# A change to a kernel

A Trainium2 kernel in raw Bass. Each change is traced through the code before it is run; then its result is given, and at the end why.

## The inputs

From the reference program:

~~~python
kernel_name = 'mk_flamingo_gated_d2_seqx_r8_62fad8'
~~~

The reference program's inputs, by name, type and shape:

~~~text
x: float32 [128, 64, 128]
ctx_1024: float32 [128, 64, 128]
mask_BxS2_bf0: bool [128, 64]
g_xattn: float32 [2]
g_ffn: float32 [2]
L0_xattn_Wq: float32 [128, 128]
L0_xattn_bq: float32 [128]
L0_xattn_Wk: float32 [128, 128]
L0_xattn_bk: float32 [128]
L0_xattn_Wv: float32 [128, 128]
L0_xattn_bv: float32 [128]
L0_xattn_Wo: float32 [128, 128]
L0_xattn_bo: float32 [128]
L0_ffn_W1: float32 [8, 128, 512]
L0_ffn_b1: float32 [8, 512]
L0_ffn_W2: float32 [8, 512, 128]
L0_ffn_b2: float32 [8, 128]
L0_ffn_Wr: float32 [128, 8]
L0_ffn_br: float32 [8]
L1_xattn_Wq: float32 [128, 128]
L1_xattn_bq: float32 [128]
L1_xattn_Wk: float32 [128, 128]
L1_xattn_bk: float32 [128]
L1_xattn_Wv: float32 [128, 128]
L1_xattn_bv: float32 [128]
L1_xattn_Wo: float32 [128, 128]
L1_xattn_bo: float32 [128]
L1_ffn_sim_matrix: float32 [128, 16]
L1_ffn_gates: float32 [16]
L1_ffn_q_proj: float32 [16, 128, 128]
L1_ffn_k_proj: float32 [16, 128, 128]
L1_ffn_v_proj: float32 [16, 128, 128]
L1_ffn_o_proj: float32 [16, 128, 128]
~~~

## The kernel

This version passes the check below. Parts that the changes do not touch are left out, as marked.

~~~python
from contextlib import ExitStack
import numpy as np
import concourse.bass as bass
from concourse import mybir
ALU = mybir.AluOpType
ACT = mybir.ActivationFunctionType
AX_X = mybir.AxisListType.X
F32 = mybir.dt.float32
F32R = mybir.dt.float32r
BF16 = mybir.dt.bfloat16
I32 = mybir.dt.int32
U32 = mybir.dt.uint32
U8 = mybir.dt.uint8
P = 128
SEQS, LEN, D = 128, 64, 128
N = SEQS * LEN
HEADS, HD = 16, 8
UNIT = 256
# ... lines 19 to 39 left out
    def wait(self):
        self.eng.wait_ge(self.sem, self.unit * self.per_unit + self.n)
# ... lines 42 to 48 left out
def flamingo(nc, a, out):
    ctx = ExitStack()
    with ctx:
# ... lines 52 to 64 left out
        earlier = sb("earlier", [P, P], BF16)
# ... lines 66 to 163 left out
        x3 = [sb(f"x3{b}", [P, 2, D]) for b in range(2)]
# ... lines 165 to 180 left out
        qkv = [sb(f"qkv{t}", [P, 3, D]) for t in range(2)]
# ... lines 182 to 190 left out
        pbT = sb("pbT", [P, UNIT])
# ... lines 192 to 197 left out
        m0 = bank("m0")
# ... lines 199 to 201 left out
        po = bank("po")
        part_bank = ((s_bank[0], s_bank[1], po), (s_bank[2], s_bank[3], tb))
        names = ("vec_ln", "pool_ln", "rstd_ready", "xn_ready", "residual_ready",
                 "xc_in_psum", "xcT_ready", "qk_in_psum", "qk_ready", "v_in_psum", "v_ready", "scores_in_psum",
                 "vec_max", "scores_ready", "exp_ready", "probT_in_psum", "probT_ready", "pv_in_psum",
                 "vec_rden", "heads_ready", "oT_in_psum", "oT_ready", "y_in_psum", "x_mid_ready", "pad_row_ready",
                 "pool_pad", "vec_ln2", "pool_ln2", "rstd2_ready", "xn2_ready", "x1T_in_psum", "x1T_ready",
# ... lines 209 to 218 left out
        dense_used = [sem(f"dense_used_{t}") for t in range(2)]
# ... lines 220 to 223 left out
        fnames = ("nrm_steps", "nrm_ready", "gate_steps", "gate_logits", "wexp_ready", "w_ready",
                  "hn_lo_ready", "oh_lo_ready", "qk1_in_psum", "qk1_ready", "s1_in_psum",
                  "s1_ready", "p1_ready", "vec_s1", "vec_p1", "pn_ready", "pT_in_psum", "pT_ready", "o1_in_psum",
                  "o1_ready", "osum_ready", "res_ready")
# ... lines 228 to 238 left out
        def exists(unit):
            return not isinstance(unit, int) or 0 <= unit < UNITS
        def wait(eng, semaphore, count):
            if not isinstance(count, int) or count > 0:
                eng.wait_ge(semaphore, count)
# ... lines 244 to 342 left out
        def _(g):
# ... lines 344 to 423 left out
            def residual(layer, v, par):
                q = s[layer]
                g.wait_ge(x_loaded[layer][par], (8 + 8 * layer) * (v - par + 2))
                wait(g, q["x_mid_ready"], v - 1)
# ... lines 428 to 463 left out
            def body1(u, par):
# ... lines 465 to 478 left out
                if exists(w):
                    g.wait_ge(q["x1T_ready"], w + 1)
                    g.tensor_tensor(hn_lo[:, :], hnT[:, :], hn_hi[:, :], ALU.subtract)\
                        .then_inc(f["hn_lo_ready"], 1)
                if exists(u - 2):
                    g.wait_ge(f["o1_ready"], u - 1)
# ... lines 485 to 488 left out
                def add(into, cols, part, before, k):
                    g.wait_ge(dense_used[1], part + k + 1)
# ... lines 491 to 496 left out
                if exists(w):
                    for k in range(1, E1):
                        add(qkv[1][:, :, :].rearrange("p c n -> p (c n)"), 3 * D, *tokens_part(w), k)
# ... lines 500 to 502 left out
        def _(act):
# ... lines 504 to 507 left out
            def copy_xcT(q, v):
                if exists(v):
                    act.wait_ge(q["xc_in_psum"], v + 1)
                    wait(act, q["v_in_psum"], v)
                    act.activation(xT[:, :], m0[:, 0:256], ACT.Copy)
                    act.activation(cT[:, :, :, :], bcast(m0[:, 256:512].rearrange("p (s k) -> p s k", s=4), 2, 2),
                                   ACT.Copy).then_inc(q["xcT_ready"], 1)
            def copy_v(q, v, par):
                if exists(v):
                    act.wait_ge(q["v_in_psum"], v + 1)
                    wait(act, q["pv_in_psum"], 4 * v - 4)
                    for half in range(2):
                        rows = slice(64 * half, 64 * half + 64)
                        ins = act.activation(
                            vb[par][rows, :, :, half, 0:HD],
                            m0[rows, :].rearrange("p (s r h d) -> p s r h d", s=4, r=8, h=2)[:, :, :, half, :],
                            ACT.Copy)
                    ins.then_inc(q["v_ready"], 1)
            def exp_quad(q, v, j):
                if exists(v):
                    act.wait_ge(q["scores_ready"], 4 * v + j + 1)
                    act.activation(prob[j][:, :, :, :], prob[j][:, :, :, :], ACT.Exp, scale=SCALE)\
                        .then_inc(q["exp_ready"], 1)
# ... lines 531 to 548 left out
            def copy_pT(q, u, j):
                if exists(u):
                    act.wait_ge(q["probT_in_psum"], 4 * u + j + 1)
                    wait(act, q["pv_in_psum"], 4 * u + j - 1)
                    act.activation(pT[j % 2][:, :, :, :], tb[:, :].rearrange("p (r t n) -> p r t n", r=2, t=2),
                                   ACT.Copy).then_inc(q["probT_ready"], 1)
            def copy_oT(q, u):
                if exists(u):
                    act.wait_ge(q["oT_in_psum"], u + 1)
                    wait(act, q["y_in_psum"], u)
                    act.activation(oT[:, :, :], m0[:, 0:256].rearrange("p (t n) -> p t n", t=2), ACT.Copy)\
                        .then_inc(q["oT_ready"], 1)
            def body0(u, par):
                q = s[0]
                copy_pT(q, u, 0)
                copy_oT(q, u - 1)
                exp_quad(q, u + 1, 0)
                apply_norm(0, u + 2, par)
                copy_pT(q, u, 1)
                if exists(u - 2):
                    act.wait_ge(q["logits_ready"], u - 1)
                    act.activation(ex[:, :, 0:E0], lg[:, :, 0:E0], ACT.Exp).then_inc(q["exp8_ready"], 1)
                copy_xcT(q, u + 2)
                exp_quad(q, u + 1, 1)
                copy_pT(q, u, 2)
                apply_second_norm(0, u - 1, lambda t: xr[1 - par][:, t, 0:D], lambda t: xr[1 - par][:, t, D:2 * D])
                exp_quad(q, u + 1, 2)
                copy_pT(q, u, 3)
                if exists(u - 1):
                    act.wait_ge(q["x1T_in_psum"], u)
                    act.activation(x1T[:, :, :], m0[:, 0:256].rearrange("p (t n) -> p t n", t=2), ACT.Copy)\
                        .then_inc(q["x1T_ready"], 1)
                copy_v(q, u + 2, par)
                exp_quad(q, u + 1, 3)
            units(act, body0)
            def slot(sl, n, par, rnd):
                if slot_exists(sl):
                    act.wait_ge(b["hT_in_psum"], sl + 1)
                    act.activation(hT[par][:, :], tb[:, :], ACT.Copy).then_inc(b["hT_ready"], 1)
                if slot_exists(sl + 3):
                    act.wait_ge(b["xT_in_psum"], sl + 4)
                    act.activation(xsT[1 - par][:, :], m0[:, 0:P], ACT.Copy).then_inc(b["xT_ready"], 1)
                if slot_exists(sl + 2):
                    act.wait_ge(b["h_ready"], sl + 3)
                    act.activation(hb[par][:, :], hb[par][:, :], ACT.Gelu).then_inc(b["gelu_ready"], 1)
            slots(act, slot)
            def body1(u, par):
                q = s[1]
                w = u - 2
                copy_pT(q, u, 0)
# ... lines 599 to 616 stand in the diff
                if exists(u - 1):
# ... lines 618 to 624 stand in the diff
                    act.activation(ohT[:, :], m0[:, 0:256], ACT.Copy).then_inc(f["o1_ready"], 1)
                copy_v(q, u + 2, par)
                exp_quad(q, u + 1, 3)
                if exists(u - 1):
                    act.wait_ge(q["logits_ready"], u)
                    act.activation(ex[:, :, :], lg[:, :, :], ACT.Exp).then_inc(f["wexp_ready"], 1)
                def scale(src, cols, weight, before, k, into):
                    if k > 0:
                        wait(act, dense_added, before + max(k - 2, 0))
                        into = scaled[k % 2][:, cols]
                    return act.activation(into, src, ACT.Copy, scale=weight)
                if exists(w):
                    part, before = outputs_part(w)
                    if not exists(u - 1):
                        act.wait_ge(f["res_ready"], w)
                    for k in range(4):
                        act.wait_ge(dense_filled[1], part + k + 1)
                        for e in range(4):
                            cols = slice(D * e, D * e + D)
                            ins = scale(part_bank[1][k % 3][:, cols], cols, wg[par][:, 1, 4 * k + e:4 * k + e + 1],
                                        before, k, osum[:, e, :])
                        ins.then_inc(dense_used[1], 1)
                if exists(u - 1):
                    part, before = tokens_part(u - 1)
                    act.wait_ge(f["w_ready"], u)
                    for k in range(E1):
                        act.wait_ge(dense_filled[1], part + k + 1)
                        scale(part_bank[1][(4 + k) % 3][:, 0:3 * D], slice(0, 3 * D), wg[1 - par][:, 1, k:k + 1], before, k,
                              qkv[1][:, :, :].rearrange("p c n -> p (c n)")).then_inc(dense_used[1], 1)
                if isinstance(u, int) and u < 0:
                    for c in (2 * u + 4, 2 * u + 5):
                        act.wait_ge(stage_loaded[c % 2], 64 * (c // 2 + 1))
                        act.activation(proj_hi[:, 4 * c:4 * c + 4, :, :].rearrange("p e c n -> p (e c n)"),
                                       stage[c % 2][:, :, :, :].rearrange("p e c n -> p (e c n)"), ACT.Copy)\
                            .then_inc(upper_ready, 1)
            units(act, body1)
        @block.vector
        def _(v):
            v.wait_ge(setup["consts"], 1)
            v.wait_ge(load["attn"], 16 * 8)
            v.wait_ge(load["small"], 16 * 15)
# ... lines 666 to 702 left out
            def second_stats(layer, u, x):
                q = s[layer]
                v.wait_ge(q["x_mid_ready"], u + 1)
                wait(v, q["xn2_ready"], u)
                if layer == 1:
                    wait(v, f["nrm_ready"], u)
                apart(v)
                stats(q["vec_ln2"], u, x, st6b, mvb)
            def shift_quad(q, w, j):
                if exists(w):
                    v.wait_ge(q["scores_in_psum"], 4 * w + j + 1)
                    step = Steps(v, q["vec_max"], w * QUADS + j, 1)
                    sc = s_bank[j][:, :].rearrange("p (a k) -> p a k", k=LEN)
                    step(v.tensor_reduce(mx[:, j, :], sc, AX_X, ALU.max))
                    wait(v, q["probT_in_psum"], 4 * w - 3 + j)
                    v.scalar_tensor_tensor(out=prob[j][:, :, :, :].rearrange("p r t k -> p (r t) k"), in0=sc,
                                           scalar=MASKED, in1=bcast(mx[:, j, :], LEN, 2),
                                           op0=ALU.max, op1=ALU.subtract).then_inc(q["scores_ready"], 1)
            def copy_qk(layer, w):
                q = s[layer]
                if exists(w):
# ... lines 724 to 726 left out
                    v.scalar_tensor_tensor(out=kx[:, :, :], in0=bcast(m1[:, 256:512], 4, 1),
                                           scalar=bcol[:, 2 * layer + 1:2 * layer + 2],
                                           in1=bcast(head_of[:, :], UNIT, 2), op0=ALU.add, op1=ALU.mult)\
                        .then_inc(q["qk_ready"], 1)
# ... lines 731 to 739 left out
            def add_residual(layer, u, par, dst):
                q = s[layer]
                v.wait_ge(q["y_in_psum"], u + 1)
                v.wait_ge(q["residual_ready"], u + 1)
                v.scalar_tensor_tensor(out=dst, in0=m1[:, 0:256].rearrange("p (t n) -> p t n", t=2),
                                       scalar=tg[:, layer:layer + 1], in1=xb[par][:, :, :],
                                       op0=ALU.mult, op1=ALU.add).then_inc(q["x_mid_ready"], 1)
# ... lines 747 to 792 left out
            def body0(u, par):
                q = s[0]
                first_stats(0, u + 2, par)
                shift_quad(q, u + 1, 0)
# ... lines 797 to 799 left out
                shift_quad(q, u + 1, 1)
                if exists(u - 1):
                    wait(v, scattered[1 - par], 16 * (u - 2 + par))
                    add_residual(0, u - 1, 1 - par, xr[1 - par][:, :, 0:D])
                    second_stats(0, u - 1, xr[1 - par])
                router_rank(u - 2)
                shift_quad(q, u + 1, 2)
                router_place(u - 2, par)
                copy_qk(0, u + 2)
                shift_quad(q, u + 1, 3)
# ... lines 810 to 875 left out
                                                 scalar=rnrm[:, t:t + 1], in1=sgate[:, :],
                                                 op0=ALU.mult, op1=ALU.subtract)
                ins.then_inc(f["gate_logits"], 1)
            def gate_top(u, step):
                v.wait_ge(f["gate_logits"], u + 1)
                apart(v)
                for t in range(2):
                    step.free(v.max(top[:, t, :], lg[:, t, :]))
                step.free(v.tensor_scalar(gm[:, :, :], lg[:, :, :], 0.0, None, ALU.is_gt))
            def gate_index(step):
                step.wait()
                apart(v)
                for t in range(2):
                    step.free(v.max_index(topi[:, t, :], top[:, t, :], lg[:, t, :]))
                step.free(v.tensor_scalar(idle[:, :], top[:, :, 0], 0.0, None, ALU.is_le))
                step.free(v.tensor_scalar(gtop[:, :], top[:, :, 0], 0.0, None, ALU.max))
            def gate_shift(step):
                step.wait()
                v.scalar_tensor_tensor(out=lg[:, :, :], in0=lg[:, :, :], scalar=0.0, in1=bcast(gtop[:, :], E1, 2),
                                       op0=ALU.max, op1=ALU.subtract).then_inc(s[1]["logits_ready"], 1)
                for k in range(2):
                    step.free(v.tensor_tensor(fb[:, k, :, :], iota[:, :, :],
                                              topi[:, :, k:k + 1].broadcast_to([P, 2, E1]), ALU.is_equal))
            def gate_mask(step):
                step.wait()
                step(v.tensor_tensor(fb[:, 0, :, :], fb[:, 0, :, :], fb[:, 1, :, :], ALU.add))
                step(v.tensor_tensor(fb[:, 0, :, :], fb[:, 0, :, :], bcast(idle[:, :], E1, 2), ALU.mult))
                step.free(v.tensor_tensor(gm[:, :, :], gm[:, :, :], fb[:, 0, :, :], ALU.add))
            def gate_softmax(u, step, w):
                v.wait_ge(f["wexp_ready"], u + 1)
                if not exists(u + 2):
                    wait(v, dense_used[1], 20 * (u - 1))
                step.wait()
                step(v.tensor_tensor(w[:, :, :], ex[:, :, :], gm[:, :, :], ALU.mult))
                step(v.tensor_reduce(den[:, :], w[:, :, :], AX_X, ALU.add))
                step(v.reciprocal(gate[:, :], den[:, :]))
                step.end()
                v.tensor_tensor(w[:, :, :], w[:, :, :], bcast(gate[:, :], E1, 2), ALU.mult)\
                    .then_inc(f["w_ready"], 1)
            def body1(u, par):
                q = s[1]
# ... lines 917 to 936 stand in the diff
                    step = Steps(v, f["vec_p1"], w, 2)
# ... lines 938 to 944 stand in the diff
                if exists(u - 1):
                    gate_norm(u - 1, gates)
                    gate_logits(u - 1, gates)
                    gate_top(u - 1, gates)
                normalise(q, u)
                if exists(u - 1):
                    gate_index(gates)
                for k in range(4):
                    if exists(u - 1):
                        if k == 0:
                            gate_shift(gates)
                        if k == 1:
                            gate_mask(gates)
                        if k == 2:
                            gate_softmax(u - 1, gates, wg[1 - par])
                    if exists(w):
                        part, _ = outputs_part(w)
                        v.wait_ge(dense_filled[0], part + k + 1)
                        v.tensor_tensor(outs[:, 4 * k:4 * k + 4, :],
                                        part_bank[0][k % 3][:, :].rearrange("p (e n) -> p e n", e=4),
                                        bcast(wg[par][:, 0, 4 * k:4 * k + 4], D, 2), ALU.mult)\
                            .then_inc(dense_used[0], 1)
                if exists(u - 1):
                    v.wait_ge(f["w_ready"], u)
                for k in range(E1):
                    if exists(u - 1):
                        part, _ = tokens_part(u - 1)
                        v.wait_ge(dense_filled[0], part + k + 1)
                        acc = qkv[0][:, :, :].rearrange("p c n -> p (c n)")
                        if k == 0:
                            v.tensor_scalar(acc, part_bank[0][4 % 3][:, 0:3 * D], wg[1 - par][:, 0, 0:1], None, ALU.mult)\
                                .then_inc(dense_used[0], 1)
                        else:
                            v.wait_ge(dense_used[0], part + k)
                            v.scalar_tensor_tensor(out=acc, in0=part_bank[0][(4 + k) % 3][:, 0:3 * D],
                                                   scalar=wg[1 - par][:, 0, k:k + 1], in1=acc,
                                                   op0=ALU.mult, op1=ALU.add).then_inc(dense_used[0], 1)
                    if exists(w):
                        if k in (2, 5):
                            half = slice(64 * (k // 5), 64 * (k // 5) + 64)
                            v.wait_ge(dense_used[0], outputs_part(w)[0] + 4)
# ... lines 986 to 991 left out
                        if k == 10:
                            v.wait_ge(f["osum_ready"], 3 * w + 3)
                            wait(v, out_sem[par], 8 * (w - par))
                            v.scalar_tensor_tensor(out=res[par][:, :, :], in0=oall[:, :, :],
                                                   scalar=tg[:, 3:4], in1=x3[par][:, :, :],
                                                   op0=ALU.mult, op1=ALU.add).then_inc(f["res_ready"], 1)
                if isinstance(u, int) and u < 0:
                    for c in (2 * u + 4, 2 * u + 5):
                        v.wait_ge(upper_ready, c + 1)
                        rows = slice(4 * c, 4 * c + 4)
                        v.tensor_tensor(proj_lo[:, rows, :, :].rearrange("p e c n -> p (e c n)"),
                                        stage[c % 2][:, :, :, :].rearrange("p e c n -> p (e c n)"),
                                        proj_hi[:, rows, :, :].rearrange("p e c n -> p (e c n)"), ALU.subtract)\
                            .then_inc(split_done, 1)
            units(v, body1)
        @block.tensor
        def _(pe):
            pe.wait_ge(setup["consts"], 1)
            pe.wait_ge(load["attn"], 16 * 8)
            pe.wait_ge(load["small"], 16 * 15)
            for k in range(4):
                ins = pe.transpose(s_bank[k][:, 0:P], wraw[:, k, :], ident[:, :])
            ins.then_inc(setup["tensor"], 1)
            pe.wait_ge(setup["vec_done"], 2)
            for l in range(2):
                pe.matmul(m1[:, P * l:P * l + P], bvb[:, l, :], wo[l][:, :], start=True, stop=True)
            pe.matmul(m1[:, 256:256 + E1], onesf[:, :], simq[:, :], start=True, stop=True)\
                .then_inc(setup["tensor"], 1)
            pe.wait_ge(setup["vec_done"], 10)
            def since(*users):
                for unit, semaphore, count in users:
                    if exists(unit):
                        pe.wait_ge(semaphore, count)
                        return
            def transpose_in(layer, v, par):
                q = s[layer]
                if exists(v):
                    since((v - 3, q["oT_ready"], v - 2), (v - 1, q["v_ready"], v))
                    pe.wait_ge(ctx_loaded[layer][par], 8 * (v - par + 2))
                    pe.wait_ge(q["xn_ready"], v + 1)
                    for t in range(2):
                        pe.transpose(m0[:, P * t:P * t + P], xn[:, t, :], ident[:, :])
                    for t in range(2):
                        ins = pe.transpose(m0[:, P * (2 + t):P * (3 + t)], cin[par][:, t, :], ident[:, :])
                    ins.then_inc(q["xc_in_psum"], 1)
            def queries_keys(layer, v):
                q = s[layer]
                if exists(v):
                    if layer == 0:
# ... lines 1041 to 1047 stand in the diff
                        .then_inc(q["qk_in_psum"], 1)
            def values(layer, v):
                q = s[layer]
                if exists(v):
                    if layer == 1:
                        since((v - 4, f["o1_ready"], v - 3), (v - 3, q["x1T_ready"], v - 2),
                              (v, q["xcT_ready"], v + 1))
                    else:
                        since((v - 3, q["x1T_ready"], v - 2), (v, q["xcT_ready"], v + 1))
                    for seq in range(4):
                        ins = pe.matmul(m0[:, P * seq:P * seq + P], cT[:, seq, :, :].rearrange("c a k -> c (a k)"),
                                        wv[layer][:, :], start=True, stop=True)
                    ins.then_inc(q["v_in_psum"], 1)
            def scores(layer, v, par, j):
                q = s[layer]
                if exists(v):
                    if j == 0:
                        pe.wait_ge(q["qk_ready"], v + 1)
                        if layer == 1:
                            pe.wait_ge(q["pad_row_ready"], v + 1)
                    if layer == 1 and j % 2 == 0:
                        wait(pe, dense_used[j // 2], 20 * v - 44)
                    wait(pe, q["scores_ready"], 4 * v - 3 + j)
                    if layer == 0:
                        mask, rows = mask_chunk, LEN
                    else:
                        mask, rows = mask_causal[par], LEN + 2
                    pe.matmul(s_bank[j][:, :], mask_rows[0:rows, :, :], mask[0:rows, :, :], start=True, stop=False,
                              skip_group_check=True)
                    quad = slice(32 * j, 32 * j + 32)
                    for seq in range(4):
                        t, half = divmod(seq, 2)
                        own = slice(LEN * seq, LEN * seq + LEN)
                        ins = pe.matmul(s_bank[j][64 * half:64 * half + 64, UNIT * t:UNIT * t + UNIT], qT[quad, own],
                                        kx[quad, :, own], start=False, stop=True, skip_group_check=True)
                    ins.then_inc(q["scores_in_psum"], 1)
            def transpose_probs(q, u, j):
                if exists(u):
                    pe.wait_ge(q["exp_ready"], 4 * u + j + 1)
                    wait(pe, q["probT_ready"], 4 * u + j)
                    if j == 0 and q is s[1]:
                        wait(pe, dense_used[1], 20 * u - 26)
                    for t in range(2):
                        for r in range(2):
                            col = P * (2 * t + r)
                            ins = pe.transpose(tb[:, col:col + P], prob[j][:, t, 2 * r:2 * r + 2, :], ident[:, :])
                    ins.then_inc(q["probT_in_psum"], 1)
            def weigh_values(q, u, par, j):
                if exists(u):
                    pe.wait_ge(q["probT_ready"], 4 * u + j + 1)
                    if j == 0:
                        pe.wait_ge(q["v_ready"], u + 1)
                        wait(pe, q["heads_ready"], u)
                    apart(pe)
                    for seq in range(4):
                        t, half = divmod(seq, 2)
                        for r in range(2):
                            col = 2 * VW * (8 * t + 2 * j + r)
                            ins = pe.matmul(po[64 * half:64 * half + 64, col:col + 2 * VW],
                                            pT[j % 2][:, t, r, 64 * half:64 * half + 64],
                                            vb[par][:, seq, 2 * j + r, :, :].rearrange("p h c -> p (h c)"),
                                            start=True, stop=True, skip_group_check=True)
                    ins.then_inc(q["pv_in_psum"], 1)
            def transpose_heads(layer, u):
                q = s[layer]
                if exists(u):
                    if layer == 0:
                        since((u + 2, q["v_ready"], u + 3), (u - 1, q["x1T_ready"], u))
                    else:
                        since((u + 2, q["v_ready"], u + 3), (u - 2, f["o1_ready"], u - 1))
                    pe.wait_ge(q["heads_ready"], u + 1)
                    for t in range(2):
                        ins = pe.transpose(m0[:, P * t:P * t + P], on[:, t, :], ident[:, :])
                    ins.then_inc(q["oT_in_psum"], 1)
            def output(layer, u):
                q = s[layer]
                if exists(u):
# ... lines 1125 to 1131 stand in the diff
                    ins.then_inc(q["y_in_psum"], 1)
            def normed_transpose(layer, w, src):
                q = s[layer]
                if exists(w):
                    since((w + 3, q["xcT_ready"], w + 4), (w, q["oT_ready"], w + 1))
                    pe.wait_ge(q["xn2_ready"], w + 1)
                    for t in range(2):
                        ins = pe.transpose(m0[:, P * t:P * t + P], src(t), ident[:, :])
                    ins.then_inc(q["x1T_in_psum"], 1)
            def router_logits(w):
                q = s[0]
                if exists(w):
                    since((w + 3, q["qk_ready"], w + 4), (w - 1, route["rank_steps"], 6 * w))
                    pe.wait_ge(q["x1T_ready"], w + 1)
                    for t in range(2):
                        ins = pe.matmul(m1[:, E0 * t:E0 * t + E0], x1T[:, t, :], wr[:, :], start=True, stop=True)
                    ins.then_inc(q["logits_in_psum"], 1)
            def router_rank(w):
                if exists(w):
                    since((w + 1, s[0]["x_mid_ready"], w + 2))
                    pe.wait_ge(route["onehot_ready"], 2 * w + 2)
                    for t in range(2):
                        pe.matmul(m1[:, E0 * t:E0 * t + E0], earlier[:, :], onehot[:, t, :], start=True, stop=False)
                        ins = pe.matmul(m1[:, E0 * t:E0 * t + E0], onesb[:, :], seen[:, t, :], start=False, stop=True)
                    ins.then_inc(route["rank_in_psum"], 1)
            def body0(u, par):
                q = s[0]
                scores(0, u + 1, 1 - par, 0)
                transpose_probs(q, u, 0)
                router_logits(u - 2)
                transpose_heads(0, u - 1)
                scores(0, u + 1, 1 - par, 1)
                transpose_probs(q, u, 1)
                weigh_values(q, u, par, 0)
                output(0, u - 1)
                transpose_in(0, u + 2, par)
                scores(0, u + 1, 1 - par, 2)
                router_rank(u - 2)
                transpose_probs(q, u, 2)
                weigh_values(q, u, par, 1)
                scores(0, u + 1, 1 - par, 3)
                queries_keys(0, u + 2)
                transpose_probs(q, u, 3)
                weigh_values(q, u, par, 2)
                normed_transpose(0, u - 1, lambda t: xr[1 - par][:, t, D:2 * D])
                weigh_values(q, u, par, 3)
# ... lines 1178 to 1181 left out
            pe.matmul(m1[:, 64:65], earlier[:, :], onesb[:, 0:1], start=True, stop=True)\
                .then_inc(routed["count_in_psum"], 1)
            pe.wait_ge(routed["table"], 2)
            pe.wait_ge(load["moe"], 16 * 4)
            def expert_of(sl):
                return pe.value_load(slot_e[0:1, bass.ds(sl, 1)], min_val=0, max_val=E0 - 1)
            def slot(sl, n, par, rnd):
                if slot_exists(sl):
                    wait(pe, b["hT_ready"], sl)
                    pe.wait_ge(b["gelu_ready"], sl + 1)
                    for j in range(FJ):
                        ins = pe.transpose(tb[:, P * j:P * j + P], hb[par][:, P * j:P * j + P], ident[:, :])
                    ins.then_inc(b["hT_in_psum"], 1)
                if slot_exists(sl + 2):
                    e = expert_of(sl + 2)
                    wait(pe, b["h_ready"], sl + 1)
                    pe.wait_ge(b["xT_ready"], sl + 3)
                    pe.matmul(s_bank[par][:, :], xsT[par][:, :], w1[:, bass.ds(e * F0, F0)], start=True, stop=True)\
                        .then_inc(b["h_in_psum"], 1)
                if slot_exists(sl + 3):
                    nx = (n + 3) % RING0
                    pe.wait_ge(slot_loaded[nx], 16 * (rnd + (n + 3) // RING0 + 1))
                    pe.transpose(m0[:, 0:P], xs[nx][:, D:2 * D], ident[:, :]).then_inc(b["xT_in_psum"], 1)
                if slot_exists(sl):
                    e = expert_of(sl)
                    wait(pe, b["vec_y"], sl)
                    pe.wait_ge(b["hT_ready"], sl + 1)
                    for j in range(FJ):
                        ins = pe.matmul(po[:, 0:D], hT[par][:, P * j:P * j + P],
                                        w2[:, bass.ds((e * FJ + j) * D, D)], start=(j == 0), stop=(j == FJ - 1))
                    ins.then_inc(b["y_in_psum"], 1)
            slots(pe, slot)
            pe.wait_ge(b["y_ready"], SLOTS)
            def expert_parts(bank, cols, at, hi, lo, of):
                tile = slice(P * at, P * at + P)
                pe.matmul(bank[:, 0:cols], hi[:, tile], of(proj_hi), start=True, stop=False)
                pe.matmul(bank[:, 0:cols], hi[:, tile], of(proj_lo), start=False, stop=False)
                return pe.matmul(bank[:, 0:cols], lo[:, tile], of(proj_hi), start=False, stop=True)
            def body1(u, par):
                q = s[1]
                w = u - 2
# ... lines 1223 to 1230 stand in the diff
                    for c in range(2):
                        for t in range(2):
# ... lines 1233 to 1240 stand in the diff
                    for t in range(2):
                        for half in range(2):
                            seq = slice(LEN * (2 * t + half), LEN * (2 * t + half) + LEN)
# ... lines 1244 to 1269 stand in the diff
                    else:
                        wait(pe, dense_used[0], tokens_part(u - 2)[0] + E1)
                    pe.wait_ge(q["x1T_ready"], u)
                    for t in range(2):
# ... lines 1274 to 1286 stand in the diff
                if exists(u + 1) and (exists(w) or exists(u - 1)):
                    pe.wait_ge(q["scores_ready"], 4 * u + 8)
                def part_bank_is_free(t, n, part):
                    if n - 3 >= (0 if exists(w) else 4):
                        pe.wait_ge(dense_used[t], part - 2)
                    elif not exists(u + 1) and n < 3:
                        pe.wait_ge(dense_used[t], part - n)
                    if n == 2:
                        since((u, q["heads_ready"], u + 1))
                if exists(w):
                    part, _ = outputs_part(w)
                    pe.wait_ge(f["oh_lo_ready"], w + 1)
                    for k in range(4):
                        for t in range(2):
                            part_bank_is_free(t, k, part + k)
                            expert_parts(part_bank[t][k % 3], 4 * D, t, oh_hi, oh_lo,
                                         lambda p: p[:, 4 * k:4 * k + 4, 3, :]).then_inc(dense_filled[t], 1)
                if exists(u - 1):
                    part, _ = tokens_part(u - 1)
                    pe.wait_ge(f["hn_lo_ready"], u)
                    if not exists(w):
                        pe.wait_ge(split_done, E1 // 4)
                        since((u, q["heads_ready"], u + 1))
                    for k in range(E1):
                        for t in range(2):
                            part_bank_is_free(t, 4 + k, part + k)
                            expert_parts(part_bank[t][(4 + k) % 3], 3 * D, t, hn_hi, hn_lo,
                                         lambda p: p[:, k, 0:3, :]).then_inc(dense_filled[t], 1)
            units(pe, body1)
def kernel(**inputs):
    import numpy as _np
    import concourse.bacc as _bacc
    from concourse import mybir as _mybir
    from concourse.bass_utils import run_bass_kernel_spmd as _run
    nc = _bacc.Bacc("TRN2", target_bir_lowering=False, num_devices=1)
    arrays, args = {}, {}
    for name in inputs:
        x = _np.ascontiguousarray(inputs[name])
        if name in ("x", "ctx_1024"):
            x = x.reshape(-1, x.shape[-1])
        arrays[f"in_{name}"] = x
# ... lines 1328 to 1333 left out
~~~

## The check

Each version is built for the chip and then run in the instruction-level simulator with its race detector on. The run must end, and the outputs must be finite and agree with the reference within bounds. A version can fail by a data race, a semaphore race, a deadlock, NaN or inf, wrong values, a read of memory that it has not written, or a refusal by the build. The simulator fills memory that was never written with NaN and refuses most reads of bytes that still belong to an earlier tile.

## Change 1, to the kernel above

~~~diff
--- before.py
+++ after.py
@@ -599,18 +599,19 @@
                 copy_oT(q, u - 1)
                 exp_quad(q, u + 1, 0)
                 apply_norm(1, u + 2, par)
+                copy_pT(q, u, 1)
+                copy_xcT(q, u + 2)
+                exp_quad(q, u + 1, 1)
+                copy_pT(q, u, 2)
                 if exists(w):
                     act.wait_ge(f["s1_ready"], w + 1)
                     for half in range(2):
                         rows = slice(64 * half, 64 * half + 64)
                         ins = act.activation(pbd[rows, :, half, :], sd[rows, :, :], ACT.Exp, scale=SCALE_H)
                     ins.then_inc(f["p1_ready"], 1)
-                copy_pT(q, u, 1)
-                copy_xcT(q, u + 2)
-                exp_quad(q, u + 1, 1)
-                copy_pT(q, u, 2)
+                exp_quad(q, u + 1, 2)
                 apply_second_norm(1, u - 1, lambda t: x3[1 - par][:, t, :], lambda t: hn[:, t, :])
-                exp_quad(q, u + 1, 2)
+                copy_pT(q, u, 3)
                 if exists(w):
                     act.wait_ge(f["pT_in_psum"], w + 1)
                     act.activation(pbT[:, :], tb[:, 0:256], ACT.Copy).then_inc(f["pT_ready"], 1)
@@ -618,7 +619,6 @@
                     act.wait_ge(q["x1T_in_psum"], u)
                     act.activation(hn_hi[:, :], m0[:, 0:256], ACT.Copy)
                     act.activation(hnT[:, :], m0[:, 0:256], ACT.Copy).then_inc(q["x1T_ready"], 1)
-                copy_pT(q, u, 3)
                 if exists(w):
                     act.wait_ge(f["o1_in_psum"], w + 1)
                     act.activation(oh_hi[:, :], m0[:, 0:256], ACT.Copy)
@@ -917,20 +917,22 @@
                 w = u - 2
                 first_stats(1, u + 2, par)
                 shift_quad(q, u + 1, 0)
+                shift_quad(q, u + 1, 1)
+                if exists(u - 1):
+                    add_residual(1, u - 1, 1 - par, x3[1 - par][:, :, :])
+                    second_stats(1, u - 1, x3[1 - par])
                 if exists(w):
                     v.wait_ge(f["qk1_in_psum"], w + 1)
                     v.tensor_copy(qkT[:, :, :], m1[:, :].rearrange("p (a n) -> p a n", a=2))\
                         .then_inc(f["qk1_ready"], 1)
+                shift_quad(q, u + 1, 2)
+                if exists(w):
                     v.wait_ge(f["s1_in_psum"], w + 1)
                     sc = m1[:, 0:2 * LEN].rearrange("p (t k) -> p t k", t=2)
                     step = Steps(v, f["vec_s1"], w, 1)
                     step(v.tensor_reduce(smx[:, :], sc, AX_X, ALU.max))
                     v.tensor_tensor(sd[:, :, :], sc, bcast(smx[:, :], LEN, 2), ALU.subtract)\
                         .then_inc(f["s1_ready"], 1)
-                shift_quad(q, u + 1, 1)
-                if exists(u - 1):
-                    add_residual(1, u - 1, 1 - par, x3[1 - par][:, :, :])
-                    second_stats(1, u - 1, x3[1 - par])
                 if exists(w):
                     v.wait_ge(f["p1_ready"], w + 1)
                     pb = pbd[:, :, :, :].rearrange("p t h k -> p t (h k)")
@@ -938,7 +940,6 @@
                     step(v.tensor_reduce(srs[:, :], pb, AX_X, ALU.add))
                     step(v.reciprocal(srs[:, :], srs[:, :]))
                     v.tensor_tensor(pb, pb, bcast(srs[:, :], P, 2), ALU.mult).then_inc(f["pn_ready"], 1)
-                shift_quad(q, u + 1, 2)
                 copy_qk(1, u + 2)
                 shift_quad(q, u + 1, 3)
                 gates = Steps(v, f["gate_steps"], u - 1, GATE)
@@ -1041,7 +1042,8 @@
                         since((v - 4, route["rank_steps"], 6 * (v - 4) + 2), (v - 3, q["x_mid_ready"], v - 2),
                               (v - 1, q["qk_ready"], v))
                     else:
-                        since((v - 3, q["x_mid_ready"], v - 2), (v - 1, q["qk_ready"], v))
+                        since((v - 4, f["s1_ready"], v - 3), (v - 3, q["x_mid_ready"], v - 2),
+                              (v - 1, q["qk_ready"], v))
                     pe.wait_ge(q["xcT_ready"], v + 1)
                     pe.matmul(m1[:, 0:256], wq[layer][:, :], xT[:, :], start=True, stop=True)
                     pe.matmul(m1[:, 256:512], wk[layer][:, :], cT[:, :, 0, :], start=True, stop=True)\
@@ -1125,7 +1127,7 @@
                     if layer == 0:
                         since((u - 1, route["router_steps"], 5 * (u - 1) + 1), (u + 2, q["qk_ready"], u + 3))
                     else:
-                        since((u - 1, f["s1_ready"], u), (u + 2, q["qk_ready"], u + 3))
+                        since((u + 2, q["qk_ready"], u + 3), (u - 2, f["s1_ready"], u - 1))
                     pe.wait_ge(q["oT_ready"], u + 1)
                     for t in range(2):
                         ins = pe.matmul(m1[:, P * t:P * t + P], oT[:, t, :], wo[layer][:, :], start=True, stop=True)
@@ -1223,8 +1225,14 @@
                 scores(1, u + 1, 1 - par, 0)
                 transpose_probs(q, u, 0)
                 transpose_heads(1, u - 1)
-                if exists(w):
-                    since((u + 1, q["qk_ready"], u + 2), (u - 2, q["x_mid_ready"], u - 1))
+                scores(1, u + 1, 1 - par, 1)
+                transpose_probs(q, u, 1)
+                weigh_values(q, u, par, 0)
+                output(1, u - 1)
+                transpose_in(1, u + 2, par)
+                scores(1, u + 1, 1 - par, 2)
+                if exists(w):
+                    since((u - 1, q["x_mid_ready"], u), (u - 3, f["s1_ready"], u - 2))
                     part, before = tokens_part(w)
                     pe.wait_ge(dense_used[0], part + E1)
                     pe.wait_ge(dense_added, before + E1 - 1)
@@ -1233,8 +1241,8 @@
                             col = UNIT * c + P * t
                             ins = pe.transpose(m1[:, col:col + P], qkv[t][:, c, :], ident[:, :])
                     ins.then_inc(f["qk1_in_psum"], 1)
-                scores(1, u + 1, 1 - par, 1)
-                transpose_probs(q, u, 1)
+                transpose_probs(q, u, 2)
+                weigh_values(q, u, par, 1)
                 if exists(w):
                     pe.wait_ge(f["qk1_ready"], w + 1)
                     apart(pe)
@@ -1244,26 +1252,26 @@
                             ins = pe.matmul(m1[64 * half:64 * half + 64, LEN * t:LEN * t + LEN], qkT[:, 0, seq],
                                             qkT[:, 1, seq], start=True, stop=True, skip_group_check=True)
                     ins.then_inc(f["s1_in_psum"], 1)
-                transpose_in(1, u + 2, par)
-                weigh_values(q, u, par, 0)
-                output(1, u - 1)
-                scores(1, u + 1, 1 - par, 2)
-                transpose_probs(q, u, 2)
-                weigh_values(q, u, par, 1)
                 scores(1, u + 1, 1 - par, 3)
+                queries_keys(1, u + 2)
+                transpose_probs(q, u, 3)
+                weigh_values(q, u, par, 2)
                 if exists(w):
                     if exists(u):
-                        pe.wait_ge(q["probT_ready"], 4 * u + 3)
+                        pe.wait_ge(q["probT_ready"], 4 * u + 4)
                     pe.wait_ge(f["pn_ready"], w + 1)
                     for t in range(2):
                         ins = pe.transpose(tb[:, P * t:P * t + P], pbd[:, t, :, :], ident[:, :])
                     ins.then_inc(f["pT_in_psum"], 1)
-                queries_keys(1, u + 2)
                 normed_transpose(1, u - 1, lambda t: hn[:, t, :])
-                weigh_values(q, u, par, 2)
-                if exists(w):
+                weigh_values(q, u, par, 3)
+                if exists(w):
+                    since((u - 1, q["x1T_ready"], u), (w - 1, f["o1_ready"], w))
                     pe.wait_ge(f["pT_ready"], w + 1)
-                transpose_probs(q, u, 3)
+                    for t in range(2):
+                        ins = pe.matmul(m0[:, P * t:P * t + P], qkv[t][:, 2, :], pbT[:, P * t:P * t + P],
+                                        start=True, stop=True)
+                    ins.then_inc(f["o1_in_psum"], 1)
                 if exists(u - 1):
                     if exists(u + 1):
                         pe.wait_ge(q["scores_ready"], 4 * u + 5)
@@ -1274,13 +1282,6 @@
                         ins = pe.matmul(s_bank[0][:, E1 * t:E1 * t + E1], hnT[:, P * t:P * t + P], simn[:, :],
                                         start=True, stop=True)
                     ins.then_inc(q["logits_in_psum"], 1)
-                if exists(w):
-                    since((u - 1, q["x1T_ready"], u), (w - 1, f["o1_ready"], w))
-                    for t in range(2):
-                        ins = pe.matmul(m0[:, P * t:P * t + P], qkv[t][:, 2, :], pbT[:, P * t:P * t + P],
-                                        start=True, stop=True)
-                    ins.then_inc(f["o1_in_psum"], 1)
-                weigh_values(q, u, par, 3)
                 values(1, u + 2)
                 if exists(u - 1):
                     pe.wait_ge(f["gate_logits"], u)
~~~

### Trace

1. Hunks, all layer 1, w = u-2.
- Scalar `body1`: the `s1_ready` Exp into `pbd` moves after `copy_pT(q, u, 2)`; `exp_quad(u+1, 2)` precedes `apply_second_norm`; `copy_pT(q, u, 3)` precedes the `pbT` copy (`tb`, `probT_ready`, `pT_in_psum`).
- Vector `body1`: `shift_quad 1`, `add_residual`, `second_stats` move before the `qkT` copy; `shift_quad 2` sits between the `qkT` copy and the s1 block (`m1`).
- `queries_keys`: new first user `(v - 4, s1_ready, v - 3)`.
- `output`: `qk_ready` is tried first, then `s1_ready`.
- Tensor `body1`: `output` and `transpose_in` come before the qk1 transposes into `m1`, with a new `since`; `queries_keys` comes before the pT transposes, which wait `probT_ready >= 4u+4`; the o1 matmuls (`m0`) precede the logits matmul; `pT_ready` moves to them.

2. `m1` order per tensor trip u: output(u-1), qk1(w), s1(w), queries_keys(u+2).
- `output(1, u-1)` waits `qk_ready >= u+2`, the copy of unit u+1, the last reader in trip u-1.
- In the tail trip u = UNITS-1, unit u+1 is missing, so it waits `s1_ready >= u-2`, which is s1(u-3), the last reader in trip u-1.
- qk1 waits `x_mid_ready >= u`, the `add_residual(u-1)` read. With u-1 missing (u = UNITS+1) it waits `s1_ready >= u-2`.
- s1 waits `qk1_ready`. `queries_keys(u+2)` waits `s1_ready >= u-1`, the s1 block of unit w.
- Trip u=1: v-4 = -1, so it waits `x_mid_ready >= 1`. Trip u=0 waits `qk_ready >= 2`. Each write follows its reader.

3. Deadlock on `queries_keys`? The chain is tensor scores 2, qk1, vector `qkT` copy, tensor s1, vector `shift_quad 2` and s1 block, then `s1_ready`. Everything it needs precedes `queries_keys` on the tensor queue. `second_stats` needs `xn2_ready >= u-1` from the scalar's previous trip. No cycle.

4. Deadlock on the pT transposes? They need `probT_ready >= 4u+4` and `pn_ready`.
- The scalar does the s1 Exp, then `exp_quad 2` (needs `shift_quad 2`), then the second norm, then `copy_pT 3`. That last needs `transpose_probs 3` and `pv_in_psum >= 4u+2`, both earlier on the tensor queue.
- The vector `pn_ready` block needs only `p1_ready`.
- o1 waits `x1T_ready >= u` and `pT_ready`, both issued on the scalar before its `o1_in_psum` wait. The waits resolve.

5. `tb` within a trip. `transpose_probs 3` waits `probT_ready >= 4u+3`, and the pT transposes wait for `copy_pT 3`. Both writes are ordered after the reads before them.

6. `tb` across trips. The last plain reader is now the `pbT` copy of unit w. Before the change, `pe.wait_ge(f["pT_ready"], w + 1)` guarded `transpose_probs 3`. Now it guards o1, still in trip u on the tensor queue. The dense parts into `part_bank[1][2]` = `tb` and the next trip's `transpose_probs 0` are issued after that wait, so they are covered.

7. `m0` order: `transpose_heads`, `transpose_in`, `normed_transpose`, o1, `values`. This is the same as before. `normed_transpose` waits `xcT_ready >= u+3`, o1 waits `x1T_ready`, and `values` waits `o1_ready >= u-1`. No change of guard.

8. `qkT`, `sd`, `pbd`, `pbT` overwrites.
- The `qkT` copy of w follows `qk1_in_psum`, incremented after s1(w-1) in tensor order. The Trainium skill (TensorE: Matmul & The Clock Gate) states that matmuls complete in program order.
- `sd(w)` is written after the vector's own `p1_ready >= w` wait of the previous trip.
- The Exp into `pbd(w)` follows `s1_ready`, hence `s1_in_psum`, which comes after the pT transposes of w-1.
- The `pbT` copy follows `pT_in_psum`, which comes after o1(w-1).

9. `x3[1-par]` write by `add_residual(u-1)`. Its previous reader is the `res` op of unit u-3, in vector trip u-1. Could the write overtake that same-engine read now that fewer waits precede it? It waits `y_in_psum >= u`. Before `output(u-1)`, tensor scores wait `dense_used >= 20v - 44`, an unchanged count. In a middle trip the vector dense increments for k above 10 complete after the `res` op, and `output` follows the tensor's dense loop, whose `part - 2` waits reach those increments. In trip u = UNITS+1 no residual is written. The op order on the vector queue is unchanged between these two.

10. `oall`, `hn` and `s_bank[0]`. The logits matmul keeps its `scores_ready >= 4u+5` and `x1T_ready` waits. `normed_transpose` waits `xn2_ready`. The qk1 block still waits `dense_used[0]` and `dense_added` before reading `qkv`. `weigh_values 3` precedes vector `normalise`, and the logits wait for nothing behind it. The bodies of `apply_norm`, `apply_second_norm`, `normalise`, `gate_norm` and the GpSimd code are left out.

11. `prob[j]`. `shift_quad j` waits `probT_in_psum >= 4(u+1)-3+j`, that is `transpose_probs(u, j)`. For j=2 that transpose follows qk1 on the tensor queue and needs `probT_ready >= 4u+2`, from `copy_pT 1`, which is issued before the scalar's s1 wait. `copy_pT 2` likewise needs only `transpose_probs 2` and `pv >= 4u+1`. This closes without a cycle.

12. No new names, shapes or allocations appear, and every moved PSUM write has a matching wait. The riskiest access is the qk1 transpose into `m1` over the y result, closed by `since((u - 1, q["x_mid_ready"], u), ...)`. The forecast is a pass, with residual risk in the tail trips and the lines left out.

Verdict before the run: it passes the check (chance of passing: 72 in 100).

### Result

The version failed with a data race.

~~~text
PsumBankConflict: PSUM bank conflict (core 0): PE WRITE(po) and the earlier DVE READ(po) both use PSUM bank 7, partitions 0-31, and nothing orders them: the earlier instruction is DVE instruction #3676 and engine PE is only synchronized with DVE instructions through #3675.
Prior Instruction I-6796 : DVE TensorScalarPtr wait:S[dense_used_0]>=593 out=[dt.float32@qkv0_set:[[384, 128], [1, 384]]] in=[dt.float32@po_set:[[512, 128], [1, 384]], dt.float32@wg1_set+13:[[32, 128], [1, 1]], dt.float32@qkv0_set:[[384, 128], [1, 384]]] op0=AluOpType.mult reverse0=False op1=AluOpType.add reverse1=False apply_transpose=False is_tensor_scalar_addr=False is_scalar_tensor_tensor=True is_tensor_tensor_scan=False negate_second_output=False  update:S[dense_used_0]++1
Current Instruction I-11707 :  PE Matmult out=[dt.float32@po_set:[[512, 64], [1, 18]]] in=[dt.float32@vb1_set:[[576, 128], [1, 18]], dt.float32@pT0_set:[[512, 128], [1, 64]]] start_tensor_calc=True stop_tensor_calc=True tile_size=(128, 64) tile_position=(0, 0) 
~~~

## Trying a fix

The PE instruction reads `vb1_set` and `pT0_set` and writes the first 18 columns of `po`: `weigh_values` with `par` 1, j = 0. The DVE read waits `dense_used_0` >= 593 and uses `wg1_set+13`, so it is token part k = 13, part 580, of unit 29 in trip 30; its increment makes 594. PE's last dense wait in that trip, `part - 2` at k = 15, is 593. In middle trips `scores` j = 0 waits 20u - 24. With 32 units, u = 31 has no `scores` for u + 1. There the qk1 block's `pe.wait_ge(dense_used[0], part + E1)` (596) used to precede `weigh_values`; moving `weigh_values(q, u, par, 0)` above it lost that order. The first `po` write needs its own wait; `transpose_probs` already has one for `tb`, and moving qk1 back would undo the change.

~~~diff
--- before.py
+++ after.py
@@ -1101,4 +1101,6 @@
                         pe.wait_ge(q["v_ready"], u + 1)
                         wait(pe, q["heads_ready"], u)
+                        if q is s[1]:
+                            wait(pe, dense_used[0], 20 * u - 24)
                     apart(pe)
                     for seq in range(4):
~~~

At u = 31 the new wait asks for 596, past the 594 of the last `po` read, so every vector dense read of trip 30 precedes the write. In middle trips it repeats the `scores` count, and at u = 0 and 1 it is not issued. Those vector operations need only parts already issued in trip 30, so no cycle is likely. The remaining risk is another tail access that leaned on the moved qk1 waits, notably through `dense_added`, in lines left out. Chance of passing: 83 in 100.

The patched version passed the check.

The patched version passes, so the run confirms the missing `dense_used[0]` order before `po` is written; it was not run on a chip. The patch cures the fault. At u = 31 it asks for 596 where 594 frees `po`, so it gives up a possible overlap with the vector parts k = 14 and 15, as the kernel before the change did. The moved hunks stay. The feared `dense_added` dependence did not show in this run. The body of `tokens_part` is left out: part 580 follows from the message as 593 less k = 13, and its assignment to unit 29 and the count 596 rest on the 20 parts per unit that printed counts such as `20 * v - 44` imply.

## Why change 1 failed

The message reports two engines on one bank and the same partitions with nothing that orders them. The Trainium skill (PSUM — Partial Sum Buffer) states that two engines on one bank and quadrant at once raise a collision error and that colliding reads return wrong data. Before the change, the qk1 block's wait stood ahead of the first `po` write on the in-order tensor queue, in the tail as well. `heads_ready` comes from earlier vector work and does not cover the dense reads. A chip would be harmed when the two overlap, or when the write lands before the read of the same columns (not run).

The trace in hindsight. No step visited `po`. Step 1 never listed the moved `weigh_values` calls, and steps 2, 5, 6 and 7 covered only `m1`, `tb` and `m0`. Step 10 noted that "The qk1 block still waits `dense_used[0]` and `dense_added` before reading `qkv`", taking that wait to guard only the block's own reads. It also guarded every later tensor instruction. Step 9 stated without limit that tensor scores wait `dense_used >= 20v - 44` before `output(u-1)`; that is false at u = 31 and u = 32, where unit u + 1 does not exist and `scores` issues nothing.

The printed `part_bank = ((s_bank[0], s_bank[1], po), ...)` shows the shared bank. Listing the `dense_used[0]` waits before that matmul in its own trip of the failing version leaves only the one in `scores`, under `if exists(v)`. Step 12's "every moved PSUM write has a matching wait" is therefore false, and the tail trips it left as "residual risk" held the fault. The `m1` counts of step 2 recount correctly. The patched version gives `weigh_values` a wait that does not depend on unit u + 1.

To carry over. When a block moves later on an engine's queue, list every instruction that now precedes its waits and find the last conflicting access to each PSUM bank or buffer they touch, aliases such as `part_bank` included. Check the covering wait in the last trips, where a call under `exists(...)` drops out together with its waits.
